# A change to a kernel

A Trainium2 kernel in Tile for eight cores. Each change is traced through the code before it is run; then its result is given, and at the end why.

## The inputs

From the reference program:

~~~python
kernel_name = 'mk_decoder_postln_d1_seqx_r8_e45917'
~~~

The reference program's inputs, by name, type and shape, before any split over the cores:

~~~text
x: bfloat16 [4, 256, 128]
ctx_1024: bfloat16 [4, 512, 128]
L0_attn_Wq: bfloat16 [128, 128]
L0_attn_bq: bfloat16 [128]
L0_attn_Wk: bfloat16 [128, 128]
L0_attn_bk: bfloat16 [128]
L0_attn_Wv: bfloat16 [128, 128]
L0_attn_bv: bfloat16 [128]
L0_attn_Wo: bfloat16 [128, 128]
L0_attn_bo: bfloat16 [128]
L0_xattn_Wq: bfloat16 [128, 128]
L0_xattn_bq: bfloat16 [128]
L0_xattn_Wk: bfloat16 [128, 128]
L0_xattn_bk: bfloat16 [128]
L0_xattn_Wv: bfloat16 [128, 128]
L0_xattn_bv: bfloat16 [128]
L0_ffn_Wr: bfloat16 [8, 128]
L0_ffn_br: bfloat16 [8]
L0_ffn_W1: bfloat16 [8, 512, 128]
L0_ffn_b1: bfloat16 [8, 512]
L0_ffn_W2: bfloat16 [8, 128, 512]
L0_ffn_b2: bfloat16 [8, 128]
~~~

## The kernel

This version passes the check below.

~~~python
import numpy as np
import ml_dtypes
import concourse.bass as bass
from concourse import mybir
BF = mybir.dt.bfloat16
F32 = mybir.dt.float32
U32 = mybir.dt.uint32
ALU = mybir.AluOpType
ACT = mybir.ActivationFunctionType
ET = mybir.EngineType
G8 = [list(range(8))]
AX = mybir.AxisListType
EPS = 1e-5
def input_shard_spec():
    batch = ("core_a", "core_b")
    every = ("core_a", "core_b", "hbm")
    return {
        "x": (batch, None, None),
        "ctx_1024": (batch, None, None),
        "L0_ffn_W1": (every, None, None),
        "L0_ffn_W2": (every, None, None),
        "L0_ffn_b1": (every, None),
    }
ISQ = float(1.0 / np.sqrt(8.0))
LIM_LO = 1e-25
LIM_HI = 1e25
def _tables():
    eye = np.eye(128)
    cen = eye - 1.0 / 128
    drop = eye.copy()
    drop[:, 0] -= 1.0
    drop[0, :] = 0.0
    eps = np.full((128, 2), EPS)
    eps[:, 0] = np.asarray(eps[:, 0], dtype=ml_dtypes.bfloat16).astype(np.float64)
    eps[:, 1] = EPS - eps[:, 0]
    tab_b = np.concatenate([cen, drop, eps, np.ones((128, 1)), np.full((128, 1), -1.0 / 128)], axis=1)
    io = np.broadcast_to(np.arange(8, dtype=np.float64)[None, :], (128, 8))
    row = np.arange(128)
    m = np.zeros((128, 2, 192))
    for p in range(2):
        for cc in range(2):
            key = 2 * (64 * cc + row % 64) + row // 64
            i = np.arange(128) if cc == 0 else np.arange(64, 128)
            delta = (2 * i + p)[None, :] - key[:, None]
            lg = np.where(delta > 0, -0.25 * np.log(np.maximum(delta, 1).astype(np.float64)), 0.0)
            m[:, p, 128 * cc : 128 * cc + len(i)] = np.where(delta < 0, -1e30, lg / ISQ)
    tab_a = np.concatenate([io, m.reshape(128, 384)], axis=1)
    return tab_a.astype(ml_dtypes.bfloat16), tab_b.astype(ml_dtypes.bfloat16)
def kernel(tc, ins, outs):
    nc = tc.nc
    out = outs[0]
    tab_a, tab_b = _tables()
    tab_a_d = nc.inline_tensor(tab_a, name="tab_a")
    tab_b_d = nc.inline_tensor(tab_b, name="tab_b")
    mm = nc.tensor.matmul
    tp = nc.tensor.transpose
    dve = nc.vector
    act = nc.scalar
    pool = nc.gpsimd
    with (
        tc.tile_pool(name="sb", bufs=1) as sb,
        tc.tile_pool(name="ps", bufs=1, space=bass.MemoryType.PSUM) as ps,
        tc.manual_schedule(engines={ET.PE, ET.Activation, ET.DVE, ET.SP, ET.Pool}),
    ):
        def S(shape, dt, name):
            return sb.tile(shape, dt, name=name, tag=name)
        def big(name, shape=(128, 512), dt=F32):
            return ps.tile(list(shape), dt, name=name, tag="big", bufs=4)
        def misc(name, shape, dt=F32):
            return ps.tile(list(shape), dt, name=name, tag="misc", bufs=3)
        dum = ps.tile([128, 512], F32, name="dum", tag="dum", bufs=1)
        x = S([128, 2, 128], BF, "x")
        ta = S([128, 392], BF, "ta")
        hm = S([128, 4], F32, "hm")
        w1n = S([128, 4], BF, "w1n")
        onet = S([128, 128], BF, "onet")
        epst = S([128, 128], BF, "epst")
        tb = S([128, 260], BF, "tb")
        wq = S([128, 128], BF, "wq")
        wk = S([128, 128], BF, "wk")
        wv = S([128, 128], BF, "wv")
        wo = S([128, 128], BF, "wo")
        w1 = S([128, 4, 128], BF, "w1")
        w2 = S([128, 128, 4], BF, "w2")
        ctx = S([128, 4, 128], BF, "ctx")
        wqx = S([128, 128], BF, "wqx")
        wkx = S([128, 128], BF, "wkx")
        wvx = S([128, 128], BF, "wvx")
        wrp = S([128, 128], BF, "wrp")
        b1 = S([128, 4], BF, "b1")
        bq = S([128, 1], BF, "bq")
        bv = S([128, 1], BF, "bv")
        bo = S([128, 1], BF, "bo")
        bqx = S([128, 1], BF, "bqx")
        bkx = S([128, 1], BF, "bkx")
        bvx = S([128, 1], BF, "bvx")
        b2p = S([128, 128], BF, "b2p")
        brp = S([128, 9], BF, "brp")
        ident_t = S([128, 128], BF, "ident_t")
        ident = ident_t[:]
        wz = S([128, 512], BF, "wz")
        va = S([128, 2, 16, 9], BF, "va")
        pc1 = S([128, 16, 128], BF, "pc1")
        ohp = S([128, 128], BF, "ohp")
        col = lambda k: ins[k].rearrange("(p o) -> p o", o=1)
        row = lambda k: ins[k].rearrange("(o d) -> o d", o=1)
        ld = nc.sync.dma_start
        pl = pool.dma_start
        act.preload_act_table_set("natural_log_exp_and_others")
        with nc.allow_non_contiguous_dma(reason="bias columns"):
            ld(out=x[:], in_=ins["x"][0].rearrange("(p c) d -> p c d", c=2))
            pl(out=bq[:], in_=col("L0_attn_bq"))
            pl(out=b1[:], in_=ins["L0_ffn_b1"][0].rearrange("(p c) -> p c", c=4))
            pool.memset(ident, 0.0)
            pool.affine_select(
                out=ident, in_=ident, compare_op=ALU.not_equal, fill=1.0, base=0,
                pattern=[[-1, 128]], channel_multiplier=1,
            )
            dve.memset(wz[:], 0.0)
            dve.memset(brp[:], 0.0)
            dve.memset(brp[0:1, 8:9], 1.0)
            dve.memset(wrp[:], 0.0)
            dve.memset(b2p[:], 0.0)
            dve.memset(ohp[:], 0.0)
            dve.memset(onet[:], 1.0)
            dve.memset(epst[:], EPS)
            dve.memset(va[:], 1.0)
            pv = dve.partition_id() % 2
            dve.memset(pc1[:, 0:8, 0:64], 0.0)
            dve.tensor_reduce(hm[:], ident.rearrange("p (j h e) -> p h j e", j=4, h=4), axis=AX.XY, op=ALU.add)
            dve.memset(pc1[:, 8:16, 0:64], 0.0)
            ld(out=wk[:], in_=ins["L0_attn_Wk"][:, :])
            ld(out=wq[:], in_=ins["L0_attn_Wq"][:, :])
            ld(out=ta[:], in_=tab_a_d[:, :])
            ld(out=w1[:], in_=ins["L0_ffn_W1"][0].rearrange("(p c) d -> p c d", c=4))
            ld(out=w2[:], in_=ins["L0_ffn_W2"][0].rearrange("d (p c) -> d p c", c=4))
            ld(out=tb[:], in_=tab_b_d[:, :])
            ld(out=wv[:], in_=ins["L0_attn_Wv"][:, :])
            ld(out=ctx[:], in_=ins["ctx_1024"][0].rearrange("(p c) d -> p c d", c=4))
            ld(out=wqx[:], in_=ins["L0_xattn_Wq"][:, :])
            ld(out=wkx[:], in_=ins["L0_xattn_Wk"][:, :])
            ld(out=wo[:], in_=ins["L0_attn_Wo"][:, :])
            ld(out=wvx[:], in_=ins["L0_xattn_Wv"][:, :])
            ld(out=bo[:], in_=col("L0_attn_bo"))
            ld(out=wrp[0:8, :], in_=ins["L0_ffn_Wr"][:, :])
            pl(out=bqx[:], in_=col("L0_xattn_bq"))
            pl(out=bkx[:], in_=col("L0_xattn_bk"))
            pl(out=bv[:], in_=col("L0_attn_bv"))
            pool.tensor_scalar(w1n[:], w1[:, :, 0], -1.0, None, op0=ALU.mult)
            pool.tensor_tensor(w1[:, :, 0], w1[:, :, 0], b1[:], op=ALU.add)
            pl(out=bvx[:], in_=col("L0_xattn_bv"))
            pl(out=brp[0:1, 0:8], in_=row("L0_ffn_br"))
            pl(out=b2p[0:8, :], in_=ins["L0_ffn_b2"][:, :])
        iota8 = ta[:, 0:8]
        msks = ta[:, 8:392].rearrange("p (v f) -> p v f", v=2)
        cen = tb[:, 0:128]
        drop = tb[:, 128:256]
        ones_l = tb[:, 258:259].to_broadcast([128, 128])
        eps_l = [tb[:, 256 + k : 257 + k].to_broadcast([128, 128]) for k in range(2)]
        nmean = tb[:, 259:260]
        def warm(n, cols=512):
            for _ in range(n):
                mm(dum[:, 0:cols], lhsT=wz[:, 0:128], rhs=wz[:, 0:cols], start=True, stop=True)
        warm(4)
        xT = S([128, 2, 2, 64], BF, "xT")
        xps = []
        for c in range(2):
            t = misc("xt_ps%d" % c, [128, 128], BF)
            tp(t[:], x[:, c, :], ident)
            xps.append(t)
        warm(5, 128)
        act.copy(xT[:, :, 0, :], xps[0][:].rearrange("p (k i) -> p k i", k=2))
        dve.tensor_copy(xT[:, :, 1, :], xps[1][:].rearrange("p (k i) -> p k i", k=2))
        bqf = S([128, 1], F32, "bqf")
        dve.tensor_copy(bqf[:], bq[:])
        k_ps = misc("k_ps", [128, 256])
        mm(k_ps[:], lhsT=wk[:], rhs=xT[:].rearrange("p k c i -> p (k c i)"), start=True, stop=True)
        q_ps = misc("q_ps", [128, 2, 128])
        mm(q_ps[:], lhsT=wq[:], rhs=xT[:].rearrange("p k c i -> p c k i"), start=True, stop=True)
        warm(8, 128)
        qm = S([128, 4, 128], BF, "qm")
        kT = S([128, 2, 128], BF, "kT")
        mk = S([128, 1, 192], BF, "mk")
        mx = S([128, 1, 128], BF, "mx")
        act.copy(kT[:, 0, :], k_ps[:, 0:128])
        dve.scalar_tensor_tensor(
            qm[:],
            q_ps[:, bass.ds(pv, 1), :].to_broadcast([128, 4, 128]),
            bqf[:, 0:1],
            hm[:].unsqueeze(2).to_broadcast([128, 4, 128]),
            op0=ALU.add,
            op1=ALU.mult,
        )
        act.copy(kT[:, 1, :], k_ps[:, 128:256])
        dve.tensor_copy(mk[:], msks[:, bass.ds(pv, 1), :])
        xo = S([128, 2, 1, 64], BF, "xo")
        dve.tensor_copy(xo[:], xT[:, :, bass.ds(pv, 1), :])
        w1_ps = misc("w1_ps", [128, 4, 128])
        def w1_prep(c):
            mm(w1_ps[:, c, :], lhsT=w1[:, c, :], rhs=ident, start=(c == 0), stop=False, skip_group_check=True)
            mm(w1_ps[:, c, :], lhsT=w1n[:, c : c + 1].to_broadcast([128, 128]), rhs=ident, start=False, stop=True, skip_group_check=True)
        hd = lambda j: slice(4 * j, 4 * j + 4)
        pc0 = S([128, 16, 128], BF, "pc0")
        s0 = [big("s0_%d" % j, [128, 4, 128]) for j in range(4)]
        def pre0(j):
            mm(s0[j][:], lhsT=ident, rhs=mk[:, :, 0:128].to_broadcast([128, 4, 128]), start=True, stop=False)
        def sc0(j, start):
            mm(s0[j][:], lhsT=kT[32 * j : 32 * j + 32, 0, :], rhs=qm[32 * j : 32 * j + 32, :, :], start=start, stop=True)
        act.activation(mx[:], mk[:, :, 0:128], ACT.Exp, scale=ISQ)
        sc0(0, True)
        sc0(1, True)
        pre0(2)
        sc0(2, False)
        pre0(3)
        sc0(3, False)
        for c in range(4):
            w1_prep(c)
        for j in range(4):
            act.activation(pc0[:, hd(j), :], s0[j][:], ACT.Exp, scale=ISQ)
        m1 = S([128, 512], BF, "m1")
        m2 = S([128, 512], BF, "m2")
        we1 = S([128, 8, 512], BF, "we1")
        we2 = S([128, 8, 512], BF, "we2")
        def decay(eng, j):
            eng.tensor_tensor(pc0[:, hd(j), :], pc0[:, hd(j), :], mx[:].to_broadcast([128, 4, 128]), op=ALU.mult)
        decay(dve, 0)
        decay(dve, 1)
        dve.tensor_copy(m1[:], w1_ps[:].rearrange("p c f -> p (c f)"))
        s1 = [big("s1_%d" % j, [128, 4, 64]) for j in range(4)]
        def pre1(j):
            mm(s1[j][:], lhsT=ident, rhs=mk[:, :, 128:192].to_broadcast([128, 4, 64]), start=True, stop=False)
        def sc1(j):
            mm(s1[j][:], lhsT=kT[32 * j : 32 * j + 32, 1, :], rhs=qm[32 * j : 32 * j + 32, :, 64:128], start=False, stop=True)
        def exp1(j):
            act.activation(pc1[:, hd(j), 64:128], s1[j][:], ACT.Exp, scale=ISQ)
        pre1(0)
        pre1(1)
        sc1(0)
        sc1(1)
        v_ps = misc("v_ps", [128, 2, 128])
        for cc in range(2):
            mm(v_ps[:, cc, :], lhsT=xT[:, cc, :, :].rearrange("p c i -> p (c i)"), rhs=wv[:], start=(cc == 0), stop=True, skip_group_check=True)
        dve.tensor_copy(va[:, :, :, 0:8], v_ps[:].rearrange("p c (h e) -> p c h e", e=8))
        pre1(2)
        pre1(3)
        sc1(2)
        sc1(3)
        ctw_ps = misc("ctw_ps", [128, 640], BF)
        ctw = S([128, 640], BF, "ctw")
        for c in range(4):
            tp(ctw_ps[:, 128 * c : 128 * c + 128], ctx[:, c, :], ident)
        tp(ctw_ps[:, 512:640], wvx[:], ident)
        cT = ctw[:, 0:512]
        wvT = ctw[:, 512:640]
        for j in range(4):
            exp1(j)
        aux_ps = ps.tile([128, 144], F32, name="aux_ps", tag="dum", bufs=1)
        mm(aux_ps[:, 0:128], lhsT=wkx[:], rhs=wqx[:], start=True, stop=True, skip_group_check=True)
        mm(aux_ps[:, 128:129], lhsT=wkx[:], rhs=bqx[:], start=False, stop=True, skip_group_check=True)
        mm(aux_ps[:, 129:130], lhsT=wo[:], rhs=bv[:], start=False, stop=True, skip_group_check=True)
        mm(aux_ps[:, 130:131], lhsT=wvx[:], rhs=nmean, start=False, stop=True, skip_group_check=True)
        mm(aux_ps[:, 132:140], lhsT=wrp[:], rhs=ident[:, 0:8], start=False, stop=True, skip_group_check=True)
        dve.tensor_copy(ctw[:], ctw_ps[:])
        oA = misc("oA", [128, 12, 9])
        oB = misc("oB", [128, 4, 9])
        ob = lambda h: oA[:, h, :] if h < 12 else oB[:, h - 12, :]
        def av(j, cc):
            pc = pc0 if cc == 0 else pc1
            for h in range(4 * j, 4 * j + 4):
                mm(ob(h), lhsT=pc[:, h, :], rhs=va[:, cc, h, :], start=(cc == 0 and h in (0, 12)), stop=(cc == 1), skip_group_check=True)
        for j in range(4):
            av(j, 0)
        for j in range(4):
            av(j, 1)
        w2_ps = misc("w2_ps", [128, 4, 128])
        for c in range(4):
            mm(w2_ps[:, c, :], lhsT=w2[:, :, c], rhs=cen, start=(c == 0), stop=True, skip_group_check=True)
        wqm = S([128, 128], BF, "wqm")
        am = S([128, 128], BF, "am")
        gb = S([128, 1], F32, "gb")
        wrT = S([128, 8], BF, "wrT")
        mcol = S([128, 1], BF, "mcol")
        bof = S([128, 1], BF, "bof")
        wot = S([128, 64], F32, "wot")
        rd = S([128, 16], F32, "rd")
        rng = S([128, 2, 16], F32, "rng")
        okc = S([128, 1], BF, "okc")
        flg = S([1, 1], mybir.dt.int32, "flg")
        on = S([128, 16, 8], BF, "on")
        womb = S([128, 1], BF, "womb")
        with tc.collective(replica_groups=G8, shared_outs=[we1[:], we2[:]], sems=2) as cc_:
            r1, r2 = cc_.sems
            i1 = cc_.remote_dma_broadcast_einops(we1[:], m1[:], remote_sem=r1, repeat="R p f -> S p R f")
            pool.tensor_tensor(wqm[:], wqx[:], wqx[:, 0:1].to_broadcast([128, 128]), op=ALU.subtract)
            pool.tensor_copy(wqm[:, 0:1], bqx[:])
            dve.tensor_scalar(am[:], aux_ps[:, 0:128], aux_ps[:, 0:1], None, op0=ALU.subtract)
            dve.tensor_copy(am[:, 0:1], aux_ps[:, 128:129])
            dve.tensor_tensor(bof[:], aux_ps[:, 129:130], bo[:], op=ALU.add)
            dve.tensor_copy(mcol[:], aux_ps[:, 130:131])
            pool.tensor_tensor(wot[:], wo[:, 0:64], wo[:, 64:128], op=ALU.add)
            for n in (32, 16, 8, 4, 2, 1):
                pool.tensor_tensor(wot[:, 0:n], wot[:, 0:n], wot[:, n : 2 * n], op=ALU.add)
            pool.tensor_scalar(womb[:], wot[:, 0:1], -1.0 / 128, None, op0=ALU.mult)
            dve.reciprocal(rd[:, 0:12], oA[:, :, 8])
            dve.reciprocal(rd[:, 12:16], oB[:, :, 8])
            dve.tensor_tensor(on[:, 0:12, :], oA[:, :, 0:8], rd[:, 0:12].unsqueeze(2).to_broadcast([128, 12, 8]), op=ALU.mult)
            dve.tensor_tensor(on[:, 12:16, :], oB[:, :, 0:8], rd[:, 12:16].unsqueeze(2).to_broadcast([128, 4, 8]), op=ALU.mult)
            dve.tensor_copy(wrT[:], aux_ps[:, 132:140])
            dve.tensor_scalar(rng[:, 0, :], rd[:], LIM_LO, None, op0=ALU.is_ge)
            dve.scalar_tensor_tensor(rng[:, 1, :], rd[:], LIM_HI, rng[:, 0, :], op0=ALU.is_le, op1=ALU.mult, accum_out=okc[:, 0:1])
            gb_ps = big("gb_ps", [128, 1])
            mm(gb_ps[:], lhsT=wqm[:], rhs=bkx[:], start=True, stop=True)
            act.copy(gb[:], gb_ps[:])
            act.copy(m2[:], w2_ps[:].rearrange("p c f -> p (c f)"))
            i2 = cc_.remote_dma_broadcast_einops(we2[:], m2[:], remote_sem=r2, repeat="R p f -> S p R f")
            cc_.wait_inc(r1, i1, acquire=[we1[:]])
            cc_.wait_inc(r2, i2, acquire=[we2[:]])
        g_ps = big("g_ps", [128, 512])
        mm(g_ps[:], lhsT=am[:], rhs=cT, start=True, stop=True)
        g = S([128, 512], BF, "g")
        act.activation(g[:], g_ps[:], ACT.Identity, bias=gb[:, 0:1])
        vx = S([128, 4, 128], BF, "vx")
        vxp = [big("vx_ps%d" % h, [128, 2, 128]) for h in range(2)]
        def vxmm(k):
            t = vxp[k // 2][:, k % 2, :]
            ck = cT[:, 128 * k : 128 * k + 128]
            mm(t, lhsT=ck, rhs=wvT, start=(k % 2 == 0), stop=False, skip_group_check=True)
            mm(t, lhsT=ck, rhs=mcol[:, 0:1].to_broadcast([128, 128]), start=False, stop=False, skip_group_check=True)
            mm(t, lhsT=bvx[:, 0:1].to_broadcast([128, 128]), rhs=cen, start=False, stop=True, skip_group_check=True)
        vxmm(0)
        vxmm(1)
        oT_ps = ps.tile([128, 128], BF, name="oT_ps", tag="dum", bufs=1)
        oT = S([128, 128], BF, "oT")
        tp(oT_ps[:], on[:].rearrange("p h e -> p (h e)"), ident)
        dve.tensor_copy(oT[:], oT_ps[:])
        vcT_ps = misc("vcT_ps", [128, 128])
        mm(vcT_ps[:], lhsT=cen, rhs=xo[:].rearrange("p k c i -> p (k c i)"), start=True, stop=False)
        mm(vcT_ps[:], lhsT=cen, rhs=bof[:, 0:1].to_broadcast([128, 128]), start=False, stop=False)
        ss1_ps = misc("ss1_ps", [128, 128])
        for k in range(2):
            mm(ss1_ps[:], lhsT=eps_l[k], rhs=onet[:], start=(k == 0), stop=False)
        mm(vcT_ps[:], lhsT=womb[:, 0:1].to_broadcast([128, 128]), rhs=oT[:], start=False, stop=False)
        mm(vcT_ps[:], lhsT=wo[:], rhs=oT[:], start=False, stop=True)
        sq1 = S([128, 128], BF, "sq1")
        vtT = S([128, 128], BF, "vtT")
        act.activation(sq1[:], vcT_ps[:], ACT.Square)
        dve.tensor_copy(vx[:, 0:2, :], vxp[0][:])
        dve.tensor_copy(vtT[:], vcT_ps[:])
        vxmm(2)
        mm(ss1_ps[:], lhsT=ones_l, rhs=sq1[:], start=False, stop=True)
        vxmm(3)
        act.activation(ss1_ps[0:1, :], ss1_ps[0:1, :], ACT.Ln, scale=1.0 / 128)
        act.activation(vtT[0:1, :], ss1_ps[0:1, :], ACT.Exp, scale=0.5)
        dve.tensor_copy(vx[:, 2:4, :], vxp[1][:])
        b2m = S([128, 2], F32, "b2m")
        b2c = S([128, 128], BF, "b2c")
        dve.tensor_reduce(b2m[:, 0:1], b2p[:], axis=AX.X, op=ALU.add)
        wu = ps.tile([128, 512], F32, name="wu_ps", tag="dum", bufs=1)
        def warm2(n):
            for _ in range(n):
                mm(wu[:, 0:128], lhsT=wz[:, 0:128], rhs=wz[:, 0:128], start=True, stop=True)
        ok_ps = big("ok_ps", [128, 1])
        mm(ok_ps[:], lhsT=ones_l, rhs=okc[:], start=True, stop=True)
        warm2(2)
        z = S([128, 4, 128], BF, "z")
        zps = [big("z_ps%d" % h, [128, 2, 128]) for h in range(2)]
        for c in range(4):
            mm(zps[c // 2][:, c % 2, :], lhsT=g[:, 128 * c : 128 * c + 128], rhs=vtT[:], start=(c % 2 == 0), stop=True, skip_group_check=True)
        dve.tensor_scalar(z[:, 0:2, :], zps[0][:], 0.0, None, op0=ALU.max)
        act.activation(z[:, 2:4, :], zps[1][:], ACT.Relu)
        dve.tensor_scalar(b2m[:, 1:2], b2m[:, 0:1], -1.0 / 128, None, op0=ALU.mult)
        dve.tensor_scalar(b2c[:], b2p[:], b2m[:, 1:2], None, op0=ALU.add)
        dve.tensor_scalar(flg[:], ok_ps[0:1, :], 2047.5, None, op0=ALU.is_lt)
        uT_ps = misc("uT_ps", [128, 128])
        mm(uT_ps[:], lhsT=drop, rhs=vtT[:], start=True, stop=False)
        u_ps = misc("u_ps", [128, 137])
        mm(u_ps[:, 0:128], lhsT=vtT[:], rhs=drop, start=True, stop=False, skip_group_check=True)
        ss2_ps = misc("ss2_ps", [128, 128])
        for k in range(2):
            mm(ss2_ps[:], lhsT=eps_l[k], rhs=sq1[:], start=(k == 0), stop=False)
        mm(ss2_ps[:], lhsT=eps_l[0], rhs=epst[:], start=False, stop=False)
        warm2(4)
        for c in range(4):
            mm(uT_ps[:], lhsT=vx[:, c, :], rhs=z[:, c, :], start=False, stop=(c == 3))
        sq2 = S([128, 128], BF, "sq2")
        utT = S([128, 128], BF, "utT")
        utl = S([128, 128], BF, "utl")
        act.activation(sq2[:], uT_ps[:], ACT.Square)
        dve.tensor_copy(utT[:], uT_ps[:])
        dve.tensor_tensor(utl[:], uT_ps[:], utT[:], op=ALU.subtract)
        for c in range(4):
            mm(u_ps[:, 0:128], lhsT=z[:, c, :], rhs=vx[:, c, :], start=False, stop=(c == 3), skip_group_check=True)
        warm2(1)
        mm(ss2_ps[:], lhsT=ones_l, rhs=sq2[:], start=False, stop=True)
        act.activation(ss2_ps[0:1, :], ss2_ps[0:1, :], ACT.Ln, scale=1.0 / 128)
        lg_ps = u_ps[:, 128:137]
        mm(lg_ps[:, 0:8], lhsT=utT[:], rhs=wrT[:], start=False, stop=False, skip_group_check=True)
        act.activation(utT[0:1, :], ss2_ps[0:1, :], ACT.Exp, scale=0.5)
        mm(lg_ps[:, 0:8], lhsT=utl[:], rhs=wrT[:], start=False, stop=False, skip_group_check=True)
        warm2(5)
        hs = [S([128, 4, 128], BF, "hs%d" % e) for e in range(8)]
        hp = [None] * 8
        ACT_E = (0, 1, 2, 4, 5)
        for e in (0, 1, 2, 3, 6, 7, 4, 5):
            hp[e] = big("h_ps%d" % e, [128, 4, 128])
        def hid(e):
            for c in range(4):
                mm(hp[e][:, c, :], lhsT=we1[:, e, 128 * c : 128 * c + 128], rhs=utT[:], start=(c == 0), stop=True, skip_group_check=True)
        def relu(e):
            if e in ACT_E:
                act.activation(hs[e][:], hp[e][:], ACT.Relu)
            elif e < 6:
                dve.tensor_scalar(hs[e][:], hp[e][:], 0.0, None, op0=ALU.max)
            else:
                dve.scalar_tensor_tensor(hs[e][:], hp[e][:], 0.0, mkT[:, e - 6 : e - 5, :].to_broadcast([128, 4, 128]), op0=ALU.max, op1=ALU.mult)
        us = S([128, 128], F32, "us")
        s2c = S([128, 1], F32, "s2c")
        m8 = S([128, 8], F32, "m8")
        i8 = S([128, 8], U32, "i8")
        if8 = S([128, 1], F32, "if8")
        oh = S([128, 8], F32, "oh")
        ohb = S([128, 8], BF, "ohb")
        e3 = S([128, 1], F32, "e3")
        t0 = S([128, 128], F32, "t0")
        accs = [S([128, 128], F32, "accA"), S([128, 128], F32, "accB")]
        ohT = S([128, 128], BF, "ohT")
        mkT = S([128, 2, 128], BF, "mkT")
        def yy(e, y=None, start=True, stop=True):
            if y is None:
                y = misc("y%d" % e, [128, 128])
            for c in range(4):
                mm(y[:], lhsT=hs[e][:, c, :], rhs=we2[:, e, 128 * c : 128 * c + 128], start=(start and c == 0), stop=(stop and c == 3))
            return y
        def comb(e, y, dst, prev):
            dve.scalar_tensor_tensor(dst, y[:], oh[:, e : e + 1], prev, op0=ALU.mult, op1=ALU.add)
        mm(lg_ps, lhsT=utT[:], rhs=brp[:], start=False, stop=True, skip_group_check=True)
        hid(0)
        dve.max(m8[:], lg_ps[:, 0:8])
        dve.max_index(i8[:], m8[:], lg_ps[:, 0:8])
        dve.tensor_copy(s2c[:], lg_ps[:, 8:9])
        dve.tensor_copy(if8[:], i8[:, 0:1])
        dve.tensor_copy(us[:], u_ps[:, 0:128])
        dve.tensor_scalar(ohb[:], iota8, if8[:, 0:1], None, op0=ALU.is_equal)
        dve.tensor_scalar(oh[:], iota8, if8[:, 0:1], None, op0=ALU.is_equal)
        pool.tensor_scalar(ohp[:, 0:8], oh[:], s2c[:, 0:1], None, op0=ALU.mult)
        pool.tensor_scalar(e3[:], s2c[:], s2c[:, 0:1], EPS, op0=ALU.mult, op1=ALU.mult)
        relu(0)
        hid(1)
        relu(1)
        hid(2)
        hid(3)
        relu(3)
        mk_ps = ps.tile([128, 2, 128], F32, name="mk_ps", tag="dum", bufs=1)
        for k in range(2):
            mm(mk_ps[:, k, :], lhsT=ohb[:, 6 + k : 7 + k].to_broadcast([128, 128]), rhs=ident, start=(k == 0), stop=True, skip_group_check=True)
        act.copy(mkT[:], mk_ps[:])
        relu(2)
        hid(6)
        relu(6)
        y0 = yy(0)
        act.activation(t0[:], y0[:], ACT.Copy, scale=oh[:, 0:1])
        hid(7)
        relu(7)
        hid(5)
        relu(5)
        redo_flag = nc.values_load(
            flg[0:1, 0:1],
            engines={ET.PE, ET.Activation, ET.DVE},
            skip_runtime_bounds_check_because="the flag is only compared with zero",
        )
        y1 = yy(1)
        comb(1, y1, accs[0][:], t0[:])
        hid(4)
        relu(4)
        y3 = yy(3)
        comb(3, y3, accs[1][:], us[:])
        oh_ps = ps.tile([128, 128], F32, name="oh_ps", tag="dum", bufs=1)
        mm(oh_ps[:], lhsT=ohp[:], rhs=ident, start=True, stop=True)
        act.copy(ohT[:], oh_ps[:])
        y2 = yy(2)
        comb(2, y2, accs[0][:], accs[0][:])
        yl = yy(6, stop=False)
        mm(yl[:], lhsT=ohT[:], rhs=b2c[:], start=False, stop=False)
        yy(7, yl, start=False, stop=True)
        dve.tensor_tensor(accs[1][:], yl[:], accs[1][:], op=ALU.add)
        y5 = yy(5)
        comb(5, y5, accs[0][:], accs[0][:])
        y4 = yy(4)
        comb(4, y4, accs[1][:], accs[1][:])
        acc = S([128, 128], F32, "acc")
        dve.tensor_tensor(acc[:], accs[0][:], accs[1][:], op=ALU.add)
        ss3 = S([128, 1], F32, "ss3")
        sqj = S([128, 128], F32, "sqj")
        sd = S([128, 2], F32, "sd")
        dve.scalar_tensor_tensor(sqj[:], acc[:], 1.0, acc[:], op0=ALU.mult, op1=ALU.mult, accum_out=ss3[:, 0:1])
        act.activation(sd[:, 0:1], ss3[:, 0:1], ACT.Ln, bias=e3[:, 0:1], scale=1.0 / 128)
        act.activation(sd[:, 1:2], sd[:, 0:1], ACT.Exp, scale=-0.5)
        fin = S([128, 128], BF, "fin")
        dve.tensor_scalar(fin[:], acc[:], sd[:, 1:2], None, op0=ALU.mult)
        with tc.If(redo_flag != 0):
            mk1 = S([128, 128], BF, "f_mk1")
            dve.memset(mk1[:, 0:64], -1e30)
            dve.tensor_copy(mk1[:, 64:128], mk[:, 0, 128:192])
            mks = [mk[:, 0, 0:128], mk1[:]]
            nones = S([128, 128], BF, "f_nones")
            dve.memset(nones[:], -1.0)
            mx16 = S([128, 16], F32, "f_max")
            mhi = S([128, 4, 128], BF, "f_mhi")
            mlo = S([128, 4, 128], BF, "f_mlo")
            mdg = S([128, 4, 128], F32, "f_mdg")
            fp0 = S([128, 16, 128], BF, "f_p0")
            fp1 = S([128, 16, 128], BF, "f_p1")
            fps = [fp0, fp1]
            for j in range(4):
                r = slice(32 * j, 32 * j + 32)
                for h in range(4):
                    t = big("f_s%d_%d" % (j, h), [128, 2, 128])
                    for c in range(2):
                        mm(t[:, c, :], lhsT=mks[c], rhs=ident, start=(c == 0), stop=False, skip_group_check=True)
                    for c in range(2):
                        mm(t[:, c, :], lhsT=qm[r, h, :], rhs=kT[r, c, :], start=False, stop=True, skip_group_check=True)
                    dve.tensor_reduce(mx16[:, 4 * j + h : 4 * j + h + 1], t[:], axis=AX.XY, op=ALU.max)
            for j in range(4):
                r = slice(32 * j, 32 * j + 32)
                for h in range(4):
                    dve.tensor_scalar(mdg[:, h, :], ident, mx16[:, 4 * j + h : 4 * j + h + 1], None, op0=ALU.mult)
                dve.tensor_copy(mhi[:], mdg[:])
                dve.tensor_tensor(mlo[:], mdg[:], mhi[:], op=ALU.subtract)
                for c in range(2):
                    t = big("f_e%d_%d" % (j, c), [128, 4, 128])
                    mm(t[:], lhsT=nones[:], rhs=mhi[:], start=True, stop=False)
                    mm(t[:], lhsT=nones[:], rhs=mlo[:], start=False, stop=False)
                    mm(t[:], lhsT=ident, rhs=mks[c].unsqueeze(1).to_broadcast([128, 4, 128]), start=False, stop=False)
                    mm(t[:], lhsT=kT[r, c, :], rhs=qm[r, :, :], start=False, stop=True)
                    act.activation(fps[c][:, hd(j), :], t[:], ACT.Exp, scale=ISQ)
            fo = misc("f_o", [128, 16, 9])
            for c in range(2):
                for h in range(16):
                    mm(fo[:, h, :], lhsT=fps[c][:, h, :], rhs=va[:, c, h, :], start=(c == 0 and h == 0), stop=(c == 1), skip_group_check=True)
            dve.reciprocal(rd[:], fo[:, :, 8])
            dve.tensor_tensor(on[:], fo[:, :, 0:8], rd[:].unsqueeze(2).to_broadcast([128, 16, 8]), op=ALU.mult)
            foT = misc("f_oT", [128, 128], BF)
            tp(foT[:], on[:].rearrange("p h e -> p (h e)"), ident)
            dve.tensor_copy(oT[:], foT[:])
            fvc = misc("f_vc", [128, 128])
            mm(fvc[:], lhsT=cen, rhs=xo[:].rearrange("p k c i -> p (k c i)"), start=True, stop=False)
            mm(fvc[:], lhsT=cen, rhs=bof[:, 0:1].to_broadcast([128, 128]), start=False, stop=False)
            mm(fvc[:], lhsT=womb[:, 0:1].to_broadcast([128, 128]), rhs=oT[:], start=False, stop=False)
            mm(fvc[:], lhsT=wo[:], rhs=oT[:], start=False, stop=True)
            fss = misc("f_ss1", [128, 128])
            act.activation(sq1[:], fvc[:], ACT.Square)
            dve.tensor_copy(vtT[:], fvc[:])
            for k in range(2):
                mm(fss[:], lhsT=eps_l[k], rhs=onet[:], start=(k == 0), stop=False)
            mm(fss[:], lhsT=ones_l, rhs=sq1[:], start=False, stop=True)
            act.activation(fss[0:1, :], fss[0:1, :], ACT.Ln, scale=1.0 / 128)
            act.activation(vtT[0:1, :], fss[0:1, :], ACT.Exp, scale=0.5)
            fz = big("f_z", [128, 4, 128])
            for c in range(4):
                mm(fz[:, c, :], lhsT=g[:, 128 * c : 128 * c + 128], rhs=vtT[:], start=(c == 0), stop=True, skip_group_check=True)
            act.activation(z[:], fz[:], ACT.Relu)
            fuT = misc("f_uT", [128, 128])
            fu = misc("f_u", [128, 137])
            mm(fuT[:], lhsT=drop, rhs=vtT[:], start=True, stop=False)
            for c in range(4):
                mm(fuT[:], lhsT=vx[:, c, :], rhs=z[:, c, :], start=False, stop=(c == 3))
            mm(fu[:, 0:128], lhsT=vtT[:], rhs=drop, start=True, stop=False, skip_group_check=True)
            for c in range(4):
                mm(fu[:, 0:128], lhsT=z[:, c, :], rhs=vx[:, c, :], start=False, stop=(c == 3), skip_group_check=True)
            act.activation(sq2[:], fuT[:], ACT.Square)
            dve.tensor_copy(utT[:], fuT[:])
            dve.tensor_tensor(utl[:], fuT[:], utT[:], op=ALU.subtract)
            fss2 = misc("f_ss2", [128, 128])
            for k in range(2):
                mm(fss2[:], lhsT=eps_l[k], rhs=sq1[:], start=(k == 0), stop=False)
            mm(fss2[:], lhsT=eps_l[0], rhs=epst[:], start=False, stop=False)
            mm(fss2[:], lhsT=ones_l, rhs=sq2[:], start=False, stop=True)
            mm(fu[:, 128:136], lhsT=utT[:], rhs=wrT[:], start=False, stop=False, skip_group_check=True)
            mm(fu[:, 128:136], lhsT=utl[:], rhs=wrT[:], start=False, stop=False, skip_group_check=True)
            act.activation(fss2[0:1, :], fss2[0:1, :], ACT.Ln, scale=1.0 / 128)
            act.activation(utT[0:1, :], fss2[0:1, :], ACT.Exp, scale=0.5)
            mm(fu[:, 128:137], lhsT=utT[:], rhs=brp[:], start=False, stop=True, skip_group_check=True)
            dve.max(m8[:], fu[:, 128:136])
            dve.max_index(i8[:], m8[:], fu[:, 128:136])
            dve.tensor_copy(s2c[:], fu[:, 136:137])
            dve.tensor_copy(if8[:], i8[:, 0:1])
            dve.tensor_copy(accs[0][:], fu[:, 0:128])
            dve.tensor_scalar(oh[:], iota8, if8[:, 0:1], None, op0=ALU.is_equal)
            dve.tensor_scalar(ohp[:, 0:8], oh[:], s2c[:, 0:1], None, op0=ALU.mult)
            dve.tensor_scalar(e3[:], s2c[:], s2c[:, 0:1], EPS, op0=ALU.mult, op1=ALU.mult)
            foh = misc("f_oh", [128, 128])
            mm(foh[:], lhsT=ohp[:], rhs=ident, start=True, stop=True)
            dve.tensor_copy(ohT[:], foh[:])
            fb2 = misc("f_b2", [128, 128])
            mm(fb2[:], lhsT=ohT[:], rhs=b2c[:], start=True, stop=True)
            dve.tensor_tensor(accs[0][:], fb2[:], accs[0][:], op=ALU.add)
            for e in range(8):
                fh = big("f_h%d" % e, [128, 4, 128])
                for c in range(4):
                    mm(fh[:, c, :], lhsT=we1[:, e, 128 * c : 128 * c + 128], rhs=utT[:], start=(c == 0), stop=True, skip_group_check=True)
                act.activation(hs[e][:], fh[:], ACT.Relu)
                comb(e, yy(e, misc("f_y%d" % e, [128, 128])), accs[0][:], accs[0][:])
            dve.scalar_tensor_tensor(sqj[:], accs[0][:], 1.0, accs[0][:], op0=ALU.mult, op1=ALU.mult, accum_out=ss3[:, 0:1])
            act.activation(sd[:, 0:1], ss3[:, 0:1], ACT.Ln, bias=e3[:, 0:1], scale=1.0 / 128)
            act.activation(sd[:, 1:2], sd[:, 0:1], ACT.Exp, scale=-0.5)
            dve.tensor_scalar(fin[:], accs[0][:], sd[:, 1:2], None, op0=ALU.mult)
        og = S([128, 8, 128], BF, "og")
        with tc.collective(replica_groups=G8, shared_outs=[og[:]], sems=1) as cc_:
            (r,) = cc_.sems
            inc = cc_.remote_dma_broadcast_einops(og[:], fin[:], remote_sem=r, repeat="R p f -> S p R f")
            cc_.wait_inc(r, inc, acquire=[og[:]])
        nc.sync.dma_start(
            out=out.rearrange("b (i p) d -> i b (p d)", p=2),
            in_=og[:].rearrange("i (b p) d -> i b (p d)", p=2),
        )
~~~

## The check

Each version is built for the chip and then run in the instruction-level simulator with its race detector on. The run must end, and the outputs must be finite and agree with the reference within bounds. A version can fail by a data race, a semaphore race, a deadlock, NaN or inf, wrong values, a read of memory that it has not written, or a refusal by the build. The simulator fills memory that was never written with NaN and refuses most reads of bytes that still belong to an earlier tile. Tile gives a tile its slot at its first write; tiles of one tag take their slots in the order in which the code first writes them, while other ready work may be reordered; a deadlock over slots is found when the kernel is built.

## Change 1, to the kernel above

~~~diff
--- before.py
+++ after.py
@@ -106,9 +106,14 @@
         row = lambda k: ins[k].rearrange("(o d) -> o d", o=1)
         ld = nc.sync.dma_start
         pl = pool.dma_start
+        act_ld = act.dma_start
+        act_ld(out=wk[:], in_=ins["L0_attn_Wk"][:, :])
+        act_ld(out=w1[:], in_=ins["L0_ffn_W1"][0].rearrange("(p c) d -> p c d", c=4))
+        act_ld(out=w2[:], in_=ins["L0_ffn_W2"][0].rearrange("d (p c) -> d p c", c=4))
         act.preload_act_table_set("natural_log_exp_and_others")
         with nc.allow_non_contiguous_dma(reason="bias columns"):
             ld(out=x[:], in_=ins["x"][0].rearrange("(p c) d -> p c d", c=2))
+            pt = nc.tensor.partition_id() % 2
             pl(out=bq[:], in_=col("L0_attn_bq"))
             pl(out=b1[:], in_=ins["L0_ffn_b1"][0].rearrange("(p c) -> p c", c=4))
             pool.memset(ident, 0.0)
@@ -129,28 +134,25 @@
             dve.memset(pc1[:, 0:8, 0:64], 0.0)
             dve.tensor_reduce(hm[:], ident.rearrange("p (j h e) -> p h j e", j=4, h=4), axis=AX.XY, op=ALU.add)
             dve.memset(pc1[:, 8:16, 0:64], 0.0)
-            ld(out=wk[:], in_=ins["L0_attn_Wk"][:, :])
             ld(out=wq[:], in_=ins["L0_attn_Wq"][:, :])
             ld(out=ta[:], in_=tab_a_d[:, :])
-            ld(out=w1[:], in_=ins["L0_ffn_W1"][0].rearrange("(p c) d -> p c d", c=4))
-            ld(out=w2[:], in_=ins["L0_ffn_W2"][0].rearrange("d (p c) -> d p c", c=4))
-            ld(out=tb[:], in_=tab_b_d[:, :])
             ld(out=wv[:], in_=ins["L0_attn_Wv"][:, :])
             ld(out=ctx[:], in_=ins["ctx_1024"][0].rearrange("(p c) d -> p c d", c=4))
             ld(out=wqx[:], in_=ins["L0_xattn_Wq"][:, :])
             ld(out=wkx[:], in_=ins["L0_xattn_Wk"][:, :])
+            ld(out=wvx[:], in_=ins["L0_xattn_Wv"][:, :])
+            ld(out=tb[:], in_=tab_b_d[:, :])
             ld(out=wo[:], in_=ins["L0_attn_Wo"][:, :])
-            ld(out=wvx[:], in_=ins["L0_xattn_Wv"][:, :])
             ld(out=bo[:], in_=col("L0_attn_bo"))
             ld(out=wrp[0:8, :], in_=ins["L0_ffn_Wr"][:, :])
+            ld(out=b2p[0:8, :], in_=ins["L0_ffn_b2"][:, :])
             pl(out=bqx[:], in_=col("L0_xattn_bq"))
+            pool.tensor_scalar(w1n[:], w1[:, :, 0], -1.0, None, op0=ALU.mult)
+            pool.tensor_tensor(w1[:, :, 0], w1[:, :, 0], b1[:], op=ALU.add)
             pl(out=bkx[:], in_=col("L0_xattn_bk"))
             pl(out=bv[:], in_=col("L0_attn_bv"))
-            pool.tensor_scalar(w1n[:], w1[:, :, 0], -1.0, None, op0=ALU.mult)
-            pool.tensor_tensor(w1[:, :, 0], w1[:, :, 0], b1[:], op=ALU.add)
             pl(out=bvx[:], in_=col("L0_xattn_bv"))
             pl(out=brp[0:1, 0:8], in_=row("L0_ffn_br"))
-            pl(out=b2p[0:8, :], in_=ins["L0_ffn_b2"][:, :])
         iota8 = ta[:, 0:8]
         msks = ta[:, 8:392].rearrange("p (v f) -> p v f", v=2)
         cen = tb[:, 0:128]
@@ -171,34 +173,44 @@
         warm(5, 128)
         act.copy(xT[:, :, 0, :], xps[0][:].rearrange("p (k i) -> p k i", k=2))
         dve.tensor_copy(xT[:, :, 1, :], xps[1][:].rearrange("p (k i) -> p k i", k=2))
-        bqf = S([128, 1], F32, "bqf")
-        dve.tensor_copy(bqf[:], bq[:])
+        bqm = S([128, 4], F32, "bqm")
+        dve.tensor_tensor(bqm[:], hm[:], bq[:, 0:1].to_broadcast([128, 4]), op=ALU.mult)
+        q_ps = misc("q_ps", [128, 128])
+        mm(q_ps[:], lhsT=wq[:], rhs=xT[:, :, bass.ds(pt, 1), :].rearrange("p k c i -> p (k c) i"), start=True, stop=True)
         k_ps = misc("k_ps", [128, 256])
         mm(k_ps[:], lhsT=wk[:], rhs=xT[:].rearrange("p k c i -> p (k c i)"), start=True, stop=True)
-        q_ps = misc("q_ps", [128, 2, 128])
-        mm(q_ps[:], lhsT=wq[:], rhs=xT[:].rearrange("p k c i -> p c k i"), start=True, stop=True)
-        warm(8, 128)
         qm = S([128, 4, 128], BF, "qm")
         kT = S([128, 2, 128], BF, "kT")
         mk = S([128, 1, 192], BF, "mk")
         mx = S([128, 1, 128], BF, "mx")
-        act.copy(kT[:, 0, :], k_ps[:, 0:128])
+        xo = S([128, 2, 1, 64], BF, "xo")
+        bqf = S([128, 1], F32, "bqf")
+        dve.tensor_copy(bqf[:], bq[:])
         dve.scalar_tensor_tensor(
-            qm[:],
-            q_ps[:, bass.ds(pv, 1), :].to_broadcast([128, 4, 128]),
+            qm[:, 0:2, :],
+            q_ps[:].unsqueeze(1).to_broadcast([128, 2, 128]),
             bqf[:, 0:1],
-            hm[:].unsqueeze(2).to_broadcast([128, 4, 128]),
+            hm[:, 0:2].unsqueeze(2).to_broadcast([128, 2, 128]),
             op0=ALU.add,
             op1=ALU.mult,
         )
-        act.copy(kT[:, 1, :], k_ps[:, 128:256])
+        for h in (2, 3):
+            act.activation(qm[:, h, :], q_ps[:], ACT.Identity, bias=bqm[:, h : h + 1], scale=hm[:, h : h + 1])
+        dve.tensor_copy(kT[:, 0, :], k_ps[:, 0:128])
         dve.tensor_copy(mk[:], msks[:, bass.ds(pv, 1), :])
-        xo = S([128, 2, 1, 64], BF, "xo")
+        dve.tensor_copy(kT[:, 1, :], k_ps[:, 128:256])
         dve.tensor_copy(xo[:], xT[:, :, bass.ds(pv, 1), :])
         w1_ps = misc("w1_ps", [128, 4, 128])
+        m1 = S([128, 4, 128], BF, "m1")
+        m2 = S([128, 512], BF, "m2")
+        we1 = S([128, 8, 512], BF, "we1")
+        we2 = S([128, 8, 512], BF, "we2")
         def w1_prep(c):
             mm(w1_ps[:, c, :], lhsT=w1[:, c, :], rhs=ident, start=(c == 0), stop=False, skip_group_check=True)
             mm(w1_ps[:, c, :], lhsT=w1n[:, c : c + 1].to_broadcast([128, 128]), rhs=ident, start=False, stop=True, skip_group_check=True)
+        w1_prep(0)
+        w1_prep(1)
+        dve.tensor_copy(m1[:, 0:2, :], w1_ps[:, 0:2, :])
         hd = lambda j: slice(4 * j, 4 * j + 4)
         pc0 = S([128, 16, 128], BF, "pc0")
         s0 = [big("s0_%d" % j, [128, 4, 128]) for j in range(4)]
@@ -206,26 +218,27 @@
             mm(s0[j][:], lhsT=ident, rhs=mk[:, :, 0:128].to_broadcast([128, 4, 128]), start=True, stop=False)
         def sc0(j, start):
             mm(s0[j][:], lhsT=kT[32 * j : 32 * j + 32, 0, :], rhs=qm[32 * j : 32 * j + 32, :, :], start=start, stop=True)
+        def exp0(j):
+            act.activation(pc0[:, hd(j), :], s0[j][:], ACT.Exp, scale=ISQ)
+        def decay(j):
+            dve.tensor_tensor(pc0[:, hd(j), :], pc0[:, hd(j), :], mx[:].to_broadcast([128, 4, 128]), op=ALU.mult)
         act.activation(mx[:], mk[:, :, 0:128], ACT.Exp, scale=ISQ)
         sc0(0, True)
         sc0(1, True)
-        pre0(2)
-        sc0(2, False)
-        pre0(3)
-        sc0(3, False)
-        for c in range(4):
-            w1_prep(c)
+        w1_prep(2)
+        w1_prep(3)
+        for j in (2, 3):
+            pre0(j)
+            sc0(j, False)
         for j in range(4):
-            act.activation(pc0[:, hd(j), :], s0[j][:], ACT.Exp, scale=ISQ)
-        m1 = S([128, 512], BF, "m1")
-        m2 = S([128, 512], BF, "m2")
-        we1 = S([128, 8, 512], BF, "we1")
-        we2 = S([128, 8, 512], BF, "we2")
-        def decay(eng, j):
-            eng.tensor_tensor(pc0[:, hd(j), :], pc0[:, hd(j), :], mx[:].to_broadcast([128, 4, 128]), op=ALU.mult)
-        decay(dve, 0)
-        decay(dve, 1)
-        dve.tensor_copy(m1[:], w1_ps[:].rearrange("p c f -> p (c f)"))
+            exp0(j)
+        dve.tensor_copy(m1[:, 2:4, :], w1_ps[:, 2:4, :])
+        decay(0)
+        decay(1)
+        v_ps = misc("v_ps", [128, 2, 128])
+        for cc in range(2):
+            mm(v_ps[:, cc, :], lhsT=xT[:, cc, :, :].rearrange("p c i -> p (c i)"), rhs=wv[:], start=(cc == 0), stop=True, skip_group_check=True)
+        dve.tensor_copy(va[:, :, :, 0:8], v_ps[:].rearrange("p c (h e) -> p c h e", e=8))
         s1 = [big("s1_%d" % j, [128, 4, 64]) for j in range(4)]
         def pre1(j):
             mm(s1[j][:], lhsT=ident, rhs=mk[:, :, 128:192].to_broadcast([128, 4, 64]), start=True, stop=False)
@@ -233,34 +246,11 @@
             mm(s1[j][:], lhsT=kT[32 * j : 32 * j + 32, 1, :], rhs=qm[32 * j : 32 * j + 32, :, 64:128], start=False, stop=True)
         def exp1(j):
             act.activation(pc1[:, hd(j), 64:128], s1[j][:], ACT.Exp, scale=ISQ)
-        pre1(0)
-        pre1(1)
-        sc1(0)
-        sc1(1)
-        v_ps = misc("v_ps", [128, 2, 128])
-        for cc in range(2):
-            mm(v_ps[:, cc, :], lhsT=xT[:, cc, :, :].rearrange("p c i -> p (c i)"), rhs=wv[:], start=(cc == 0), stop=True, skip_group_check=True)
-        dve.tensor_copy(va[:, :, :, 0:8], v_ps[:].rearrange("p c (h e) -> p c h e", e=8))
-        pre1(2)
-        pre1(3)
-        sc1(2)
-        sc1(3)
         ctw_ps = misc("ctw_ps", [128, 640], BF)
         ctw = S([128, 640], BF, "ctw")
-        for c in range(4):
-            tp(ctw_ps[:, 128 * c : 128 * c + 128], ctx[:, c, :], ident)
-        tp(ctw_ps[:, 512:640], wvx[:], ident)
         cT = ctw[:, 0:512]
         wvT = ctw[:, 512:640]
-        for j in range(4):
-            exp1(j)
         aux_ps = ps.tile([128, 144], F32, name="aux_ps", tag="dum", bufs=1)
-        mm(aux_ps[:, 0:128], lhsT=wkx[:], rhs=wqx[:], start=True, stop=True, skip_group_check=True)
-        mm(aux_ps[:, 128:129], lhsT=wkx[:], rhs=bqx[:], start=False, stop=True, skip_group_check=True)
-        mm(aux_ps[:, 129:130], lhsT=wo[:], rhs=bv[:], start=False, stop=True, skip_group_check=True)
-        mm(aux_ps[:, 130:131], lhsT=wvx[:], rhs=nmean, start=False, stop=True, skip_group_check=True)
-        mm(aux_ps[:, 132:140], lhsT=wrp[:], rhs=ident[:, 0:8], start=False, stop=True, skip_group_check=True)
-        dve.tensor_copy(ctw[:], ctw_ps[:])
         oA = misc("oA", [128, 12, 9])
         oB = misc("oB", [128, 4, 9])
         ob = lambda h: oA[:, h, :] if h < 12 else oB[:, h - 12, :]
@@ -268,46 +258,63 @@
             pc = pc0 if cc == 0 else pc1
             for h in range(4 * j, 4 * j + 4):
                 mm(ob(h), lhsT=pc[:, h, :], rhs=va[:, cc, h, :], start=(cc == 0 and h in (0, 12)), stop=(cc == 1), skip_group_check=True)
-        for j in range(4):
-            av(j, 0)
-        for j in range(4):
-            av(j, 1)
-        w2_ps = misc("w2_ps", [128, 4, 128])
-        for c in range(4):
-            mm(w2_ps[:, c, :], lhsT=w2[:, :, c], rhs=cen, start=(c == 0), stop=True, skip_group_check=True)
         wqm = S([128, 128], BF, "wqm")
         am = S([128, 128], BF, "am")
         gb = S([128, 1], F32, "gb")
         wrT = S([128, 8], BF, "wrT")
         mcol = S([128, 1], BF, "mcol")
         bof = S([128, 1], BF, "bof")
-        wot = S([128, 64], F32, "wot")
         rd = S([128, 16], F32, "rd")
         rng = S([128, 2, 16], F32, "rng")
         okc = S([128, 1], BF, "okc")
         flg = S([1, 1], mybir.dt.int32, "flg")
         on = S([128, 16, 8], BF, "on")
+        wom = S([128, 1], F32, "wom")
         womb = S([128, 1], BF, "womb")
+        pre1(0)
+        pre1(1)
+        sc1(0)
+        sc1(1)
+        for c in range(4):
+            tp(ctw_ps[:, 128 * c : 128 * c + 128], ctx[:, c, :], ident)
+        pre1(2)
+        sc1(2)
+        mm(aux_ps[:, 0:128], lhsT=wkx[:], rhs=wqx[:], start=True, stop=True, skip_group_check=True)
+        mm(aux_ps[:, 128:129], lhsT=wkx[:], rhs=bqx[:], start=False, stop=True, skip_group_check=True)
+        pre1(3)
+        sc1(3)
+        for j in range(4):
+            exp1(j)
+        tp(ctw_ps[:, 512:640], wvx[:], ident)
+        dve.tensor_scalar(am[:], aux_ps[:, 0:128], aux_ps[:, 0:1], None, op0=ALU.subtract)
+        dve.tensor_copy(am[:, 0:1], aux_ps[:, 128:129])
+        dve.tensor_copy(ctw[:], ctw_ps[:])
+        for j in range(4):
+            av(j, 0)
+        mm(aux_ps[:, 130:131], lhsT=wvx[:], rhs=nmean, start=False, stop=True, skip_group_check=True)
+        mm(aux_ps[:, 129:130], lhsT=wo[:], rhs=bv[:], start=False, stop=True, skip_group_check=True)
+        dve.tensor_reduce(wom[:], wo[:], axis=AX.X, op=ALU.add)
+        dve.tensor_scalar(womb[:], wom[:], -1.0 / 128, None, op0=ALU.mult)
+        av(0, 1)
+        w2_ps = big("w2_ps", [128, 4, 128])
+        for c in range(4):
+            mm(w2_ps[:, c, :], lhsT=w2[:, :, c], rhs=cen, start=(c == 0), stop=True, skip_group_check=True)
+        av(1, 1)
+        av(2, 1)
+        dve.tensor_copy(mcol[:], aux_ps[:, 130:131])
+        dve.tensor_tensor(bof[:], aux_ps[:, 129:130], bo[:], op=ALU.add)
+        av(3, 1)
+        mm(aux_ps[:, 132:140], lhsT=wrp[:], rhs=ident[:, 0:8], start=False, stop=True, skip_group_check=True)
         with tc.collective(replica_groups=G8, shared_outs=[we1[:], we2[:]], sems=2) as cc_:
             r1, r2 = cc_.sems
-            i1 = cc_.remote_dma_broadcast_einops(we1[:], m1[:], remote_sem=r1, repeat="R p f -> S p R f")
+            i1 = cc_.remote_dma_broadcast_einops(we1[:], m1[:].rearrange("p c f -> p (c f)"), remote_sem=r1, repeat="R p f -> S p R f")
             pool.tensor_tensor(wqm[:], wqx[:], wqx[:, 0:1].to_broadcast([128, 128]), op=ALU.subtract)
             pool.tensor_copy(wqm[:, 0:1], bqx[:])
-            dve.tensor_scalar(am[:], aux_ps[:, 0:128], aux_ps[:, 0:1], None, op0=ALU.subtract)
-            dve.tensor_copy(am[:, 0:1], aux_ps[:, 128:129])
-            dve.tensor_tensor(bof[:], aux_ps[:, 129:130], bo[:], op=ALU.add)
-            dve.tensor_copy(mcol[:], aux_ps[:, 130:131])
-            pool.tensor_tensor(wot[:], wo[:, 0:64], wo[:, 64:128], op=ALU.add)
-            for n in (32, 16, 8, 4, 2, 1):
-                pool.tensor_tensor(wot[:, 0:n], wot[:, 0:n], wot[:, n : 2 * n], op=ALU.add)
-            pool.tensor_scalar(womb[:], wot[:, 0:1], -1.0 / 128, None, op0=ALU.mult)
             dve.reciprocal(rd[:, 0:12], oA[:, :, 8])
+            dve.tensor_tensor(on[:, 0:12, :], oA[:, :, 0:8], rd[:, 0:12].unsqueeze(2).to_broadcast([128, 12, 8]), op=ALU.mult)
             dve.reciprocal(rd[:, 12:16], oB[:, :, 8])
-            dve.tensor_tensor(on[:, 0:12, :], oA[:, :, 0:8], rd[:, 0:12].unsqueeze(2).to_broadcast([128, 12, 8]), op=ALU.mult)
             dve.tensor_tensor(on[:, 12:16, :], oB[:, :, 0:8], rd[:, 12:16].unsqueeze(2).to_broadcast([128, 4, 8]), op=ALU.mult)
-            dve.tensor_copy(wrT[:], aux_ps[:, 132:140])
             dve.tensor_scalar(rng[:, 0, :], rd[:], LIM_LO, None, op0=ALU.is_ge)
-            dve.scalar_tensor_tensor(rng[:, 1, :], rd[:], LIM_HI, rng[:, 0, :], op0=ALU.is_le, op1=ALU.mult, accum_out=okc[:, 0:1])
             gb_ps = big("gb_ps", [128, 1])
             mm(gb_ps[:], lhsT=wqm[:], rhs=bkx[:], start=True, stop=True)
             act.copy(gb[:], gb_ps[:])
@@ -329,10 +336,12 @@
             mm(t, lhsT=bvx[:, 0:1].to_broadcast([128, 128]), rhs=cen, start=False, stop=True, skip_group_check=True)
         vxmm(0)
         vxmm(1)
-        oT_ps = ps.tile([128, 128], BF, name="oT_ps", tag="dum", bufs=1)
+        oT_ps = misc("oT_ps", [128, 128], BF)
         oT = S([128, 128], BF, "oT")
         tp(oT_ps[:], on[:].rearrange("p h e -> p (h e)"), ident)
         dve.tensor_copy(oT[:], oT_ps[:])
+        dve.tensor_copy(wrT[:], aux_ps[:, 132:140])
+        dve.scalar_tensor_tensor(rng[:, 1, :], rd[:], LIM_HI, rng[:, 0, :], op0=ALU.is_le, op1=ALU.mult, accum_out=okc[:, 0:1])
         vcT_ps = misc("vcT_ps", [128, 128])
         mm(vcT_ps[:], lhsT=cen, rhs=xo[:].rearrange("p k c i -> p (k c i)"), start=True, stop=False)
         mm(vcT_ps[:], lhsT=cen, rhs=bof[:, 0:1].to_broadcast([128, 128]), start=False, stop=False)
~~~

### Trace

1. The diff in order, without judgement.
 - Loads: `wk`, `w1`, `w2` move to the ACT queue, ahead of the table preload and outside `allow_non_contiguous_dma`. `pt` is a new parity value on PE. `tb` and `wvx` move on SP, `b2p` moves from Pool to SP, and the `w1n`/`w1` updates move up on Pool.
 - Projection: `q_ps` shrinks to [128,128], is picked by `pt` and is written before `k_ps`. `bqm` is new, `qm` is split DVE/ACT, and both `kT` copies move to DVE. `warm(8, 128)` goes.
 - `w1_prep` is split in pairs and `m1` becomes [128,4,128] with two copies.
 - `v_ps` precedes `s1`; the aux, ctw and av matmuls are interleaved; `w2_ps` moves from tag misc to big; `wot` is replaced by `wom`.
 - `am`, `bof`, `mcol`, `womb` leave the collective block; `wrT` and `okc` move after it; `oT_ps` moves from dum to misc.

2. ACT loads. Is the non-contiguous permission lost for a load that needs it? `wk` is a plain matrix. `w1` uses `"(p c) d -> p c d"`, whose last dimension is a contiguous row. `w2` uses `"d (p c) -> d p c"`, so c has step 1 and p has step 4. Each is dense in its last dimension, and the destinations have no earlier writer. The DMA page allows ACT as an HWDGE issuer for plain copies, and none of these casts. Closed.

3. Other moved loads. `ld(out=b2p[0:8, :])` follows `dve.memset(b2p[:], 0.0)` in the text, so the overlapping write carries a dependency. SP waits on DVE there, and the DVE memsets before it depend on no SP load. On Pool, `w1n` reads column 0 of `w1` before the in-place add changes it, as before; `b1` is loaded earlier on Pool. Pool waiting for `w1` cannot form a cycle, since the ACT queue issues that load first.

4. The query matmul. `xT[:, :, bass.ds(pt, 1), :]` has k of step 128 and count 2, c of count 1, i of step 1 and count 64. The `(k c)` merge has a unit dimension, so it names two blocks at step 128: a legal [128,2,64] moving operand of 128 columns. The output holds 128 fp32 columns, 512 bytes, inside a bank. The old `q_ps[:, c]` ordered its columns (k, i) for fixed c, and the new one has the same order. `pt` is computed on PE, the engine that uses it, and equals `pv` on the same core. How the rearrange helper treats a unit dimension of unequal step is not printed; the resulting pattern is expressible.

5. `qm`. Old: (q + bq)·hm. New for h = 0, 1: the same on DVE, with one PSUM input. For h = 2, 3: ACT computes `scale*in + bias` = hm·q + hm·bq, equal because hm is 0 or 1. `bqm`, `bqf` and `hm` are written before use, and scale and bias are fp32 [128,1] columns. Do ACT and DVE read the `q_ps` bank together? The Trainium skill's PSUM page counts even two reads as a collision. They touch one tile, and Tile's same-bank tracking orders a pair of engines within a tensor. Closed, with DVE first and ACT after it.

6. `w1_ps` bits. c = 0 has start=True and clears the whole bank's bits on all quadrants. c = 1 starts with flag 0 on clear bits at columns 128–255: overwrite, then add `w1n`. DVE copies columns 0–255. Then c = 2 and 3 still find clear bits and overwrite, because nothing set those columns. DVE's read and PE's next write share the bank; the same-tensor dependency makes PE wait. The DVE copy needs only c = 0 and 1, so no cycle. `m1[:, 2:4, :]` completes the buffer before the broadcast reads its flattened view of 512 columns.

7. misc slots (3), in first-write order: xt0, xt1, q, k, w1, v, ctw, oA, oB, oT, vcT, ss1.
 - k needs xt0, freed by the ACT copy to `xT`. w1 needs xt1, freed by DVE.
 - v needs q, freed by DVE and ACT `qm`, which precede everything waiting on v.
 - ctw needs k: the DVE `kT` copies are early.
 - oA, at av(0,0), needs w1: the second `m1` copy precedes the decays on DVE.
 - oB, at av(3,0), needs v: the `va` copy is before. oT needs ctw: the `ctw` copy precedes it.
 - vcT needs oA and ss1 needs oB: the reciprocals and `on` come before `oT`, while the range test reads `rd` in SBUF only.
 Every release stands earlier and waits on earlier PE work.

8. big slots (4): s0_0..3, s1_0..3, w2, gb, g, vx0, vx1, ok, z0, z1, then the hidden tiles. s1_j needs exp0(j), and exp0 precedes exp1 on ACT. w2 needs s1_0, freed by exp1(0), queued before; PE's preceding av(0,1) already needs that result. gb, g and vx0 need exp1(1..3). vx1, at vxmm(2), needs gb, freed by the ACT `gb` copy inside the collective, ahead of the `m2` copy. ok, z0 and z1 need the `m2` copy, the `g` activation and the first vx copy, all earlier. No ring appears.

9. dum slot (1): dum, aux, wu, then `mk_ps` and `oh_ps`. `aux_ps` now lives until `wrT`'s copy. `warm2` first writes wu after that DVE line, which waits only for the 132:140 matmul. With `oT_ps` moved to misc, nothing else wants this slot in between.

10. aux bits. The 0:128 matmul has start=True; 128, 130, 129 and 132:140 use start=False on disjoint columns with clear bits, so each overwrites. PE's 130 matmul waits for DVE's `am` reads, which wait for PE's 128 matmul, already issued. The 132:140 matmul waits for `mcol` and `bof`; their inputs are earlier on PE. No second start clears the bank in mid-group.

11. DVE against PE in the interleaved block. DVE runs the second `m1` copy, decays, `va`, `am`, `ctw`, `wom`, `womb`, `mcol`, `bof`. The `ctw` copy needs the `wvx` transpose, which PE issues before av. av(j,0) needs decays and `va`, both ahead on DVE. The five transposes share only ctw's 1280 bytes, one bank; the interleaved scores use other banks, so a transpose clearing bits harms no open group.

12. `wom` reduces bf16 `wo` along X into fp32, the same sum as the old tree; `womb` then scales by -1/128. `okc` is written on DVE before the `ok_ps` matmul reads it. `wrT` is written before its logits use. Readers of `bof` and `womb` come after their new writers, and the redo branch uses the same names.

13. Weighing. The riskiest new access is PE's dynamic-offset query read with the merged unit dimension. Its offsets 0 and 64 stay inside the 256-column row, and `pt` matches `pv`. The next riskiest is the split `w1_ps` bank, closed by the same-tensor dependency and by clear bits. No step met a failure, so the forecast is a pass, with a small residue for the builder's handling of the merge.

Verdict before the run: it passes the check (chance of passing: 87 in 100).

### Result

The version passed the check.

## Why change 1 passed

A near version deadlocked:

~~~text
concourse.bass_interp.DeadlockException: Deadlock detected!
Tile oT_ps_373 (needed by I-375, InstMatmult from kernel.py::341) is waiting for a slot of tag 'dum' of pool 'ps' (bufs=1); all of that tag's slots are held by aux_ps_260.
If the tiles on a line above must be live at the same time, raise bufs= for their tag or give some of them another tag.
Core 0, ins I-376, InstTensorCopy from kernel.py::342 deadlocked waiting for instruction I-375, InstMatmult from kernel.py::341 to complete in instruction I-376
Core 0, ins I-377, InstTensorCopy from kernel.py::343 deadlocked waiting for instruction I-376, InstTensorCopy from kernel.py::342 to start in instruction I-377
[cut]
~~~

From that version to this one:

~~~diff
--- before.py
+++ after.py
@@ -337,5 +337,5 @@
         vxmm(0)
         vxmm(1)
-        oT_ps = ps.tile([128, 128], BF, name="oT_ps", tag="dum", bufs=1)
+        oT_ps = misc("oT_ps", [128, 128], BF)
         oT = S([128, 128], BF, "oT")
         tp(oT_ps[:], on[:].rearrange("p h e -> p (h e)"), ident)
~~~

The easiest place to break was the single `dum` slot (`bufs=1`). Change 1 puts `dve.tensor_copy(wrT[:], aux_ps[:, 132:140])`, the last read of `aux_ps`, behind `dve.tensor_copy(oT[:], oT_ps[:])`. DVE is one of the engines under `tc.manual_schedule`, and the Trainium skill's PSUM page calls the VectorE queue strict FIFO.

In the near version `oT_ps` also had tag `dum`. The transpose I-375 waited for a slot, "all of that tag's slots are held by aux_ps_260"; I-376 waited for I-375 to complete; I-377 waited for I-376 to start. By code order I-376 is the `oT` copy and I-377 the `wrT` copy, whose read must end before `aux_ps` can release: a ring. The slot rule comes from the message, the order from the code.

`oT_ps = misc("oT_ps", [128, 128], BF)` breaks it. Counting first writes over the three `misc` slots, `oT_ps` takes the slot of `ctw_ps`, whose only read, `dve.tensor_copy(ctw[:], ctw_ps[:])`, stands far earlier on DVE. The next `dum` tile, `wu`, is first written by `warm2(2)`, after the `wrT` copy in the text.

The kernel before the change kept `oT_ps` on `dum` safely because its `wrT` copy stood inside the collective block, ahead of the `oT` copy.

On a chip. No chip run of this version is shown, and a pass in the simulator leaves that open.

The trace in hindsight. Step 9 decided it, with step 7 supplying the free `misc` slot: it follows `aux_ps` to the `wrT` copy and notes that "oT_ps moved to misc". One clause of step 9 is false: the `wrT` copy "waits only for the 132:140 matmul". It also stands on DVE behind the `oT` copy, and so behind the transpose; the near version's message shows that wait, I-377 on I-376. That link is what made the old tag fatal, and the trace did not draw it. The pass settles the doubt of step 4 about the rearrange with a unit dimension: the build took it and the values agreed. No step rested on left-out lines.

To carry over. When a change moves a PSUM tile's last read later on an engine with a fixed order, check which tile takes that slot next and whether an earlier instruction on the same engine waits for that tile.
